# A change to a kernel

A Trainium2 kernel in raw Bass. Each change is traced through the code before it is run; then its result is given, and at the end why.

## The inputs

From the reference program:

~~~python
kernel_name = 'mk_xattn_ffn_d1_seqx_r8_934b3d'
~~~

The reference program's inputs, by name, type and shape:

~~~text
x: float32 [64, 64, 128]
ctx_1024: float32 [64, 64, 128]
L0_xattn_Wq: float32 [128, 128]
L0_xattn_bq: float32 [128]
L0_xattn_Wk: float32 [128, 128]
L0_xattn_bk: float32 [128]
L0_xattn_Wv: float32 [128, 128]
L0_xattn_bv: float32 [128]
L0_xattn_Wo: float32 [128, 128]
L0_xattn_bo: float32 [128]
L0_ffn_shared_w1: float32 [256, 128]
L0_ffn_shared_w2: float32 [128, 256]
L0_ffn_expert_w1: float32 [8, 256, 128]
L0_ffn_expert_w2: float32 [8, 128, 256]
L0_ffn_router_w: float32 [8, 128]
L0_ffn_ln_gamma: float32 [128]
L0_ffn_ln_beta: float32 [128]
~~~

## The kernel

This version passes the check below. Parts that the changes do not touch are left out, as marked.

~~~python
from contextlib import ExitStack
import concourse.bass as bass
from concourse import mybir
ALU = mybir.AluOpType
ACT = mybir.ActivationFunctionType
X = mybir.AxisListType.X
F32 = mybir.dt.float32
F16 = mybir.dt.float16
BF16 = mybir.dt.bfloat16
I32 = mybir.dt.int32
P = 128
D = 128
S = 64
HEADS, HD = 16, 8
QUADS = HEADS // 4
TILE = 128
CH = 256
NB = CH // S
EXPERTS = 8
FE = 256
BLOCKS = EXPERTS + 1
LN_EPS = 1e-5
VW = HD + 1
LNE = 4.1588830833596715
ROW = 2 * D + 4
GATE, TOKEN = 2 * D, 2 * D + 1
def block_program(nc, x_in, ctx_in, wts_in, ffn_in, out):
    TOKENS = out.shape[0]
    NCH = TOKENS // CH
    NT = TOKENS // TILE
    SLOTS = -(-((TOKENS + EXPERTS * (TILE - 1)) // TILE) // 8) * 8
    STEPS = SLOTS // 2
    ROWBUFS = 6
    assert (STEPS - 8) % ROWBUFS == 0
# ... lines 35 to 41 stand in the diff
            return stack.enter_context(nc.sbuf_tensor(name, shape, dt))
        def sem(name):
            return stack.enter_context(nc.semaphore(name))
# ... lines 45 to 56 left out
        w_abs = sb("w_abs", [P, WB, 2, FE])
# ... lines 58 to 60 left out
        ones = sb("ones", [P, P])
        thr1 = sb("thr1", [P, WB, FE])
        thr2 = sb("thr2", [P, WB, D])
        s1 = sb("s1", [P, BLOCKS * 2])
# ... lines 65 to 68 left out
        x_all = sb("x_all", [P, NCH, 2, D])
        c_t = sb("c_t", [P, NCH, CH])
        x_res = sb("x_res", [P, 2, 2, D])
# ... lines 72 to 75 left out
        negmean = sb("negmean", [P, 2, 2])
        nmr = sb("nmr", [P, 2, 2])
        minus_half = sb("minus_half", [P, 2])
# ... lines 79 to 86 stand in the diff
        sel = sb("sel", [P, HEADS // 2, 2, S], BF16)
        e_t = sb("e_t", [P, 2, 2, 4, 2, S])
        rden = sb("rden", [P, HEADS])
        attn = sb("attn", [P, 2, 2, HEADS, HD])
        attnT = sb("attnT", [P, CH])
# ... lines 92 to 108 left out
        before = sb("before", [P, P], BF16)
# ... lines 110 to 148 left out
        banks = [stack.enter_context(nc.psum_tensor(f"bank{i}", [P, 512], F32)) for i in range(8)]
        A = banks[0:2]
        ST = banks[2:4]
        AV = banks[4]
        M0, M1, M2 = banks[5:8]
        XT = (banks[0], banks[7])
        F1 = ((banks[1], banks[2]), (banks[3], banks[4]))
        YY = (banks[5], banks[6])
        wts_loaded = sem("wts_loaded")
# ... lines 158 to 165 stand in the diff
        rows_free = sem("rows_free")
        out_stored = [sem("out_stored0"), sem("out_stored1")]
        consts = sem("consts")
        k_zeroed = sem("k_zeroed")
# ... lines 170 to 172 left out
        w_abs_done = sem("w_abs_done")
        w_sums_done = sem("w_sums_done")
        thr_done = sem("thr_done")
        weights_done = sem("weights_done")
# ... lines 177 to 183 left out
        q_lo_done, k_lo_done = sem("q_lo_done"), sem("k_lo_done")
        v_done = sem("v_done")
        a_done = [sem("a_done0"), sem("a_done1")]
        max_done = [sem("max_done0"), sem("max_done1")]
        negmax_turned = sem("negmax_turned")
        negmaxT_ready = sem("negmaxT_ready")
        st_done = [sem("st_done0"), sem("st_done1")]
        e_done = [sem("e_done0"), sem("e_done1")]
        av_done = sem("av_done")
        rden_done = sem("rden_done")
        attn_done = sem("attn_done")
        attn_turned = sem("attn_turned")
        attnT_ready = sem("attnT_ready")
# ... lines 197 to 205 left out
        shifted_done = sem("shifted_done")
# ... lines 207 to 209 left out
        dest_done = sem("dest_done")
# ... lines 211 to 230 left out
        g32_done = sem("g32_done")
        f2_done = sem("f2_done")
        parts_done = sem("parts_done")
# ... lines 234 to 244 stand in the diff
            return M1[64 * hp:64 * hp + 64, 0:CH].rearrange("p (x d) -> p x d", d=HD)
        def v_part(r, hp, lo=0, hi=HD):
            return v_t[64 * hp:64 * hp + 64, r].rearrange("p b pr hp d -> p hp (b pr) d")[:, hp, :, lo:hi]
        def has(j):
            return 0 <= j < NCH
        GROUPS = ((0, 1), (1, 4), (4, 8), (8, NCH))
# ... lines 251 to 262 left out
        def _(sp):
            def load_x(g):
                lo, hi = GROUPS[g]
                sp.dma_start(x_all[:, lo:hi].rearrange("p c t d -> p (c t d)"), x_in[:, lo * CH:hi * CH]).then_inc(x_loaded[g], 16)
            def load_c(g):
                lo, hi = GROUPS[g]
                sp.dma_start(c_t[:, lo:hi].rearrange("p c n -> p (c n)"), ctx_in[:, lo * CH:hi * CH]).then_inc(c_loaded[g], 16)
            def load_ffn_weights(g):
                sp.dma_start(w_in[:, 3 * g:3 * g + 3].rearrange("p e l f -> p (e l f)"),
                             ffn_in[:, 3 * g * 2 * FE:(3 * g + 3) * 2 * FE]).then_inc(ffn_w_loaded[g], 16)
            load_x(0)
            sp.dma_start(wts[:, :], wts_in).then_inc(wts_loaded, 16)
            load_c(0)
# ... lines 276 to 309 stand in the diff
                    sp.dma_start(by_expert[e * TOKENS:e * TOKENS + TILE], zeros[:, :]).then_inc(region_cleared, 16)
            def body(c, r, k):
                if k == 0:
                    load_x(3)
                    load_c(3)
# ... lines 315 to 324 stand in the diff
            sp.wait_ge(scattered[1], NCH * 16)
            def body(u, m, k):
                if k >= 2:
                    sp.wait_ge(h_turned, u - 1)
                    carry_waits(sp)
                sp.wait_ge(rows_free, u + 1)
                carry_waits(sp)
                for i in range(2):
                    row = sp.value_load(tab[0:1, 0, bass.ds(u * 2 + i, 1)], min_val=0, max_val=EXPERTS * TOKENS - TILE)
                    sp.dma_start(in_rows[:, m, i, :], by_expert[bass.ds(row, TILE), :]).then_inc(rows_loaded[m % 2], 16)
            steps(sp, body)
            for r in range(2):
                sp.wait_ge(out_stored[r], STEPS * 16)
        @block.gpsimd
        def _(pool):
# ... lines 340 to 364 left out
            for o, pat, base, cm in iotas:
                last = nc.gpsimd.iota(o, pattern=pat, base=base, channel_multiplier=cm, allow_small_or_imprecise_dtypes=True)
            last.then_inc(consts, 1)
            def x_scale(c, r, k):
                pool.wait_ge(stats_done, c + 1)
                if k >= 2:
                    pool.wait_ge(xn_ready, c - 1)
                nc.gpsimd.tensor_tensor(rstd[:, r], veps[:, r], minus_half[:, :], ALU.pow).then_inc(rstd_done, 1)
                pool.wait_ge(rstd_done, c * 2 + 1)
# ... lines 374 to 383 stand in the diff
                if k >= 1:
                    pool.wait_ge(n2_done, c * 2)
# ... lines 386 to 439 left out
        def _(pe):
            mm, tr = nc.tensor.matmul, nc.tensor.transpose
            def turn_x(c, r, k):
# ... lines 443 to 445 left out
                for i in range(2):
                    last = tr(M0[:, i * P:(i + 1) * P], xn[:, r, i, :], ident[:, :])
                last.then_inc(x_turned, 1)
            def proj_q(c, r):
                pe.wait_ge(xT_ready, c + 1)
                mm(M0[:, 0:CH], wT[:, 0, :], xT[:, r, :], start=True, stop=True).then_inc(q_proj, 1)
            def proj_k(c, k, before_it):
                pe.wait_ge(c_loaded[group_of(k)], 16)
                before_it()
                mm(M1[:, 0:CH], wT[:, 1, :], c_t[:, c], start=True, stop=True).then_inc(k_proj, 1)
            def proj_v(c, before_it):
                before_it()
                for b in range(NB):
                    src = c_t[:, c, b * S:(b + 1) * S]
                    for hp in range(2):
# ... lines 461 to 476 stand in the diff
                before_it()
# ... lines 478 to 484 stand in the diff
                for pr in range(4):
                    pair = 4 * hh + pr
                    q, m = pair // 2, (pair % 2) * 2
                    mm(ST[hh][:, pr * 128:(pr + 1) * 128], sel[:, pair].rearrange("p a b -> p (a b)"), negmaxT[:, i, :],
                       start=True, stop=False, skip_group_check=True)
# ... lines 490 to 496 stand in the diff
                for hh in range(2):
                    pe.wait_ge(e_done[hh], T + 1)
                pe.wait_ge(v_done, T // 2 * 2 + 2)
                if T >= 1:
                    pe.wait_ge(attn_done, T)
                for pair in range(HEADS // 2):
                    for b in range(2):
                        last = mm(AV[64 * b:64 * b + 64, pair * 2 * VW:(pair + 1) * 2 * VW], e_t[:, i, pair // 4, pair % 4, b, :],
                                  v_t[:, r, 2 * i + b, pair].rearrange("p a b -> p (a b)"), start=True, stop=True,
                                  skip_group_check=True)
                last.then_inc(av_done, 1)
            def turn_attn(c, r, before_it):
                pe.wait_ge(attn_done, (c + 1) * 2)
                before_it()
                carry_waits(pe)
                for i in range(2):
                    last = tr(M1[:, i * P:(i + 1) * P], attn[:, r, i].rearrange("p a b -> p (a b)"), ident[:, :])
                last.then_inc(attn_turned, 1)
            def proj_o(c, before_it):
                pe.wait_ge(attnT_ready, c + 1)
                before_it()
                for i in range(2):
                    last = mm(M0[:, i * P:(i + 1) * P], attnT[:, i * P:(i + 1) * P], woT[:, :], start=True, stop=True)
                last.then_inc(y_done, 1)
            def turn_n2(c, r, before_it):
                pe.wait_ge(n2_done, (c + 1) * 2)
                before_it()
                for i in range(2):
                    last = tr(M1[:, i * P:(i + 1) * P], rows[:, r, i, 0:D], ident[:, :])
                last.then_inc(n2_turned, 1)
            def route(c, before_it):
                pe.wait_ge(hT_ready, c + 1)
                before_it()
                for i in range(2):
                    last = mm(M2[:, i * EXPERTS:(i + 1) * EXPERTS], hT32[:, i * TILE:(i + 1) * TILE], rwT[:, :],
                              start=True, stop=True)
                last.then_inc(logits_done, 1)
            def count(c, k, before_it):
                pe.wait_ge(onehot_done, c + 1)
                if k >= 3:
                    pe.wait_ge(seen_done, c)
                before_it()
                mm(M2[:, 0:EXPERTS], before[:, :], onehot_b[:, 0, :], start=True, stop=False)
                mm(M2[:, 0:EXPERTS], ones_b[:, :], seen[:, :], start=False, stop=True)
                mm(M2[:, EXPERTS:2 * EXPERTS], before[:, :], onehot_b[:, 1, :], start=True, stop=False)
# ... lines 542 to 547 stand in the diff
                for n in range(2):
                    mm(bank[:, FE:FE + D], ones[:, :], w_abs[:, e % WB, 1, n * D:(n + 1) * D], start=(n == 0), stop=(n == 1),
                       skip_group_check=True)
                for n in range(2):
                    last = mm(bank[:, FE + D + n:FE + D + n + 1], w_abs[:, e % WB, 0, n * P:(n + 1) * P], ones[:, 0:1], start=True, stop=True,
                              skip_group_check=True)
                last.then_inc(w_sums_done, 1)
# ... lines 555 to 562 left out
            proj_k(1, 1, lambda: pe.wait_ge(k_lo_done, 1))
            mm(M2[:, 0:D], bv_col[:, 0:1].to_broadcast([P, P]), woT[:, :], start=True, stop=True).then_inc(bv_proj, 1)
            for e in range(3):
                sums(e, (ST[0], ST[1], AV)[e])
            proj_v(0, lambda: (pe.wait_ge(q_lo_done, 2), pe.wait_ge(k_lo_done, 2)))
            turn_x(2, 0, 2)
            proj_q(2, 0)
            proj_k(2, 2, lambda: pe.wait_ge(v_done, 2))
            for e in range(3, 6):
# ... lines 572 to 638 stand in the diff
            mm(M2[:, 0:EXPERTS], ones_b[:, :], seen[:, :], start=True, stop=True).then_inc(counts_done, 1)
            pe.wait_ge(attn_done, NT)
            def experts_of(u):
                return [pe.value_load(tab[0:1, 1, bass.ds(u * 2 + i, 1)], min_val=0, max_val=EXPERTS - 1) for i in range(2)]
            def turn_h(u, m, k):
                r = m % 2
                pe.wait_ge(rows_loaded[m % 2], twos(u, m % 2, 0) * 2)
                if k >= 2:
                    pe.wait_ge(h32_done, u - 1)
                for i in range(2):
                    last = tr(XT[r][:, i * TILE:(i + 1) * TILE], in_rows[:, m, i, 0:D], ident[:, :])
                last.then_inc(h_turned, 1)
            def layer1(u, r, k, experts):
# ... lines 652 to 654 left out
                for c in range(2):
                    for n, h in enumerate((h_hi, h_lo)):
                        last = mm(F1[r][0][:, c * CH:(c + 1) * CH], t1[:, 0, c, :], h[:, r, :], start=(n == 0), stop=(n == 1))
                last.then_inc(f1_done, 1)
                for i, e in enumerate(experts):
                    for c in range(2):
                        for n, h in enumerate((h_hi, h_lo)):
                            last = mm(F1[r][1][:, c * CH + i * TILE:c * CH + (i + 1) * TILE],
# ... lines 663 to 665 left out
            def layer2(u, r, k, experts):
                if k >= 2:
                    pe.wait_ge(o_done, u - 1)
                for w in range(2):
                    pe.wait_ge(g32_done, u * 2 + 1 + w)
                    for i, e in enumerate(experts):
                        o = YY[r][:, (2 * w + i) * D:(2 * w + i + 1) * D]
                        for c in range(2):
                            wt = t2[:, 0, c, :] if w == 0 else t2[:, bass.ds(e + 1, 1), c, :].rearrange("p a b -> p (a b)")
                            last = mm(o, g32[:, r, w, c, i * TILE:(i + 1) * TILE], wt, start=(c == 0), stop=(c == 1))
# ... lines 676 to 693 left out
        def _(act):
            fn = nc.scalar.activation
            def normalise(c, r, k):
# ... lines 697 to 699 left out
                for i in range(2):
                    last = fn(xn[:, r, i, :], x_all[:, c, i, :], ACT.Identity, bias=nmr[:, r, i:i + 1], scale=rstd[:, r, i:i + 1])
                last.then_inc(xn_ready, 1)
            def keep_xT(c, r, k):
                act.wait_ge(x_turned, c + 1)
                if k >= 2:
                    act.wait_ge(q_proj, c - 1)
                fn(xT[:, r, :], M0[:, 0:CH], ACT.Copy).then_inc(xT_ready, 1)
            def abs_and_sign(e):
                act.wait_ge(ffn_w_loaded[e // 3], 16)
                if e >= WB:
                    act.wait_ge(w_sums_done, e - WB + 1)
                    act.wait_ge(weights_done, e - WB + 1)
                fn(w_abs[:, e % WB].rearrange("p a b -> p (a b)"), w_in[:, e].rearrange("p a b -> p (a b)"), ACT.Abs)
                fn(w_sign[:, e % WB].rearrange("p a b -> p (a b)"), w_in[:, e].rearrange("p a b -> p (a b)"), ACT.Sign).then_inc(w_abs_done, 1)
            def q_hi(c, r, k):
                act.wait_ge(q_proj, c + 1)
# ... lines 717 to 728 stand in the diff
                if k >= 2:
                    act.wait_ge(av_done, (c - 1) * 2)
                for hp in range(2):
                    fn(v_part(r, hp), v_sums(hp), ACT.Copy).then_inc(v_done, 1)
            def keep_negmaxT(T, i, k):
                act.wait_ge(negmax_turned, T + 1)
                if k >= 1:
                    for hh in range(2):
                        act.wait_ge(st_done[hh], T - 1)
                fn(negmaxT[:, i, :], M2[:, :].bitcast(BF16)[:, 0:P], ACT.Copy).then_inc(negmaxT_ready, 1)
            def exponentials(T, i, k, hh):
                act.wait_ge(st_done[hh], T + 1)
                if k >= 2:
                    act.wait_ge(av_done, T - 1)
                fn(e_t[:, i, hh].rearrange("p a b c -> p (a b c)"), ST[hh][:, :], ACT.Exp, bias=lne_col, scale=SCALE).then_inc(e_done[hh], 1)
            def keep_attnT(c):
                act.wait_ge(attn_turned, c + 1)
                fn(attnT[:, :], M1[:, 0:CH], ACT.Copy).then_inc(attnT_ready, 1)
            def keep_hT(c):
                act.wait_ge(n2_turned, c + 1)
                fn(hT32[:, :], M1[:, 0:CH], ACT.Identity, bias=ln_col[:, 1:2], scale=ln_col[:, 0:1]).then_inc(hT_ready, 1)
# ... lines 750 to 759 left out
            for e in range(3):
                abs_and_sign(e)
            keep_v(0, 0, 0)
            normalise(2, 0, 2)
            keep_xT(2, 0, 2)
            q_hi(2, 0, 2)
            k_hi(2, 0, 2)
            for e in range(3, 6):
                abs_and_sign(e)
# ... lines 769 to 803 stand in the diff
                if k >= 2:
                    act.wait_ge(h_done, u - 1)
                fn(h32[:, r, :], XT[r][:, 0:CH], ACT.Identity, bias=ln_col[:, 1:2], scale=ln_col[:, 0:1]).then_inc(h32_done, 1)
            def silus(u, r, k, experts):
# ... lines 808 to 810 left out
                for c in range(2):
                    last = fn(g32[:, r, 0, c, :], F1[r][0][:, c * CH:(c + 1) * CH], ACT.Silu, scale=s1[:, c:c + 1])
                last.then_inc(g32_done, 1)
                act.wait_ge(f1_done, u * 2 + 2)
                for i, e in enumerate(experts):
                    for c in range(2):
                        last = fn(g32[:, r, 1, c, i * TILE:(i + 1) * TILE], F1[r][1][:, c * CH + i * TILE:c * CH + (i + 1) * TILE],
# ... lines 818 to 829 left out
        def _(dve):
# ... lines 831 to 845 left out
            def x_moments(c, r, k):
                dve.wait_ge(x_loaded[group_of(k)], 16)
                for i in range(2):
                    v.bn_stats(stats[:, i, :], x_all[:, c, i, :]).then_inc(st_chain, 1)
            def x_aggregate(c, r, k):
                if k >= 2:
                    dve.wait_ge(rstd_done, (c - 1) * 2)
                for i in range(2):
                    dve.wait_ge(st_chain, c * 4 + 1 + i)
                    carry_waits(dve)
                    v.bn_aggr(mv[:, r, i, :], stats[:, i, :]).then_inc(st_chain, 1)
            def x_eps(c, r):
                dve.wait_ge(st_chain, c * 4 + 4)
                v.tensor_scalar(negmean[:, r], mv[:, r, :, 0], -1.0, None, ALU.mult)
                v.tensor_scalar(veps[:, r], mv[:, r, :, 1], LN_EPS, None, ALU.add).then_inc(stats_done, 1)
# ... lines 861 to 864 left out
            def q_lo(c, r):
                dve.wait_ge(q_hi_done, c + 1)
                v.scalar_tensor_tensor(qk_hl[:, r, 0, 1, :], M0[:, 0:CH], b_col[:, 0:1], qk_hl[:, r, 0, 0, :],
                                       ALU.add, ALU.subtract).then_inc(q_lo_done, 1)
            def k_lo(c, r):
                dve.wait_ge(k_hi_done, c + 1)
                v.scalar_tensor_tensor(qk_hl[:, r, 1, 1, :], M1[:, 0:CH], b_col[:, 1:2], qk_hl[:, r, 1, 0, :],
                                       ALU.add, ALU.subtract).then_inc(k_lo_done, 1)
            def maxima(T, i, k, hh):
                dve.wait_ge(a_done[hh], T + 1)
                if k >= 1:
                    dve.wait_ge(negmax_turned, T - 1)
                v.tensor_reduce(negmax[:, i, 8 * hh:8 * hh + 8], A[hh][:, :].rearrange("p (a b) -> p a b", b=S),
                                X, ALU.max, negate=True).then_inc(max_done[hh], 1)
# ... lines 879 to 907 left out
            def normalise2(c, r):
                dve.wait_ge(rstd2_done, c + 1)
                for i in range(2):
                    v.tensor_scalar(rows[:, r, i, 0:D], rows[:, r, i, D:2 * D], mv2[:, i, 0:1], rstd2[:, i:i + 1],
                                    ALU.subtract, ALU.mult).then_inc(n2_done, 1)
# ... lines 913 to 934 left out
            def gate_sum(c):
                dve.wait_ge(expo_done, c + 1)
                v.tensor_reduce(expsum[:, :], expo[:], X, ALU.add).then_inc(gate_chain, 1)
            def gate(c, r):
                dve.wait_ge(gate_chain, c + 1)
                v.reciprocal(rows[:, r, :, GATE], expsum[:, :]).then_inc(row_done, 1)
            def place_pick(c):
                dve.wait_ge(pos_done, c + 1)
                v.tensor_tensor(pos8m[:], M2[:, 0:2 * EXPERTS].rearrange("p (a b) -> p a b", a=2), onehot_b[:],
                                ALU.mult).then_inc(place_chain, 1)
            def place_rows(c, r):
                dve.wait_ge(place_chain, c + 1)
                with nc.allow_low_precision(reason="whole numbers below 2 ** 24"):
                    v.tensor_reduce(dest[:, r, :], pos8m[:], X, ALU.add).then_inc(dest_done, 1)
# ... lines 949 to 959 stand in the diff
                dve.wait_ge(w_abs_done, e + 1)
                if e >= 2:
                    dve.wait_ge(weights_done, e - 1)
                over1, over2 = w_over[:, o, 0, :], w_over[:, o, 1, :].rearrange("p (c d) -> p c d", d=D)
                sign2 = w_sign[:, j, 1, :].rearrange("p (c d) -> p c d", d=D)
                rows2 = thr2[:, j, :].unsqueeze(1).to_broadcast([P, 2, D])
                v.tensor_tensor(over2, w_abs[:, j, 1, :].rearrange("p (c d) -> p c d", d=D), rows2, ALU.is_gt).then_inc(chain, 1)
                v.tensor_tensor(over1, w_abs[:, j, 0, :], thr1[:, j, :], ALU.is_gt).then_inc(chain, 1)
                dve.wait_ge(chain, n[0] + 1)
                v.scalar_tensor_tensor(w2_two[:, o], over2, 2.0, sign2, ALU.mult, ALU.mult).then_inc(chain, 1)
# ... lines 970 to 984 left out
            v.tensor_tensor(b_row[:, :], M2[:, 0:D], bo_row[:, :], ALU.add).then_inc(bo_ready, 1)
            for e in range(3):
                thresholds(e, (ST[0], ST[1], AV)[e])
            q_lo(2, 0)
            k_lo(2, 0)
            quantise(0)
            for e in range(3, 6):
                thresholds(e, (ST[0], ST[1], AV)[e - 3])
            for half in range(2):
# ... lines 994 to 1053 stand in the diff
            dve.wait_ge(counts_done, 1)
            then(v.tensor_tensor(cnt[:, :], M2[:, 0:EXPERTS], region8[:, :], ALU.subtract))
            then(v.tensor_tensor(over[:], cnt[:, :].unsqueeze(2).to_broadcast([P, EXPERTS, NT]), thr[:], ALU.is_gt))
            then(v.tensor_reduce(tiles8[:, :], over[:], X, ALU.add))
            then(v.tensor_tensor(prod8[:], tiles8[:, :].unsqueeze(1).to_broadcast([P, EXPERTS, EXPERTS]), tri8[:], ALU.mult))
            v.tensor_tensor(next8[:, 0:EXPERTS - 1], cnt[:, 1:EXPERTS], cnt[:, 0:EXPERTS - 1], ALU.subtract)
            v.tensor_scalar(next8[:, EXPERTS - 1:EXPERTS], cnt[:, EXPERTS - 1:EXPERTS], -1.0, None, ALU.mult)
# ... lines 1061 to 1087 left out
            def finish_rows(u, m, k):
# ... lines 1089 to 1093 left out
                for i in range(2):
                    v.scalar_tensor_tensor(o_part[:, i, :], YY[r][:, (2 + i) * D:(3 + i) * D], in_rows[:, m, i, GATE:GATE + 1],
                                           in_rows[:, m, i, D:2 * D], ALU.mult, ALU.add).then_inc(part_done, 1)
                v.scalar_tensor_tensor(o_idx_f[:, :], in_rows[:, m, :, TOKEN], -NOWHERE, valid[:, bass.ds(u * 2, 2)],
                                       ALU.add, ALU.mult).then_inc(o_chain, 1)
                dve.wait_ge(part_done, u * 2 + 2)
                if k >= 2:
                    dve.wait_ge(out_stored[r], twos(u, r, -2) * 2)
                v.tensor_tensor(o_rows[:, r], YY[r][:, 0:2 * D].rearrange("p (a b) -> p a b", a=2), o_part[:],
# ... lines 1103 to 1105 left out
            def body(u, m, k):
                r = m % 2
                if k + 1 < STEPS:
# ... lines 1109 to 1115 stand in the diff
            finish_rows(STEPS - 1, (STEPS - 1) % ROWBUFS, STEPS - 1)
WTS = 5 * P + 13
def kernel(**inputs):
# ... lines 1119 to 1144 left out
~~~

## The check

Each version is built for the chip and then run in the instruction-level simulator with its race detector on. The run must end, and the outputs must be finite and agree with the reference within bounds. A version can fail by a data race, a semaphore race, a deadlock, NaN or inf, wrong values, a read of memory that it has not written, or a refusal by the build. The simulator fills memory that was never written with NaN and refuses most reads of bytes that still belong to an earlier tile. The race detector takes semaphore waits and drains, with what follows from them, as order. Queue order serves between TensorE's matmuls and transposes, except in the row-tile case below; on another engine it does not order a compute instruction's write after an earlier compute instruction's read, whatever the distance. It also counts as data races, when nothing orders them, two engines on one PSUM bank and 32-partition quadrant, reads included; two matmuls from different row tiles of one tiling mode into one bank and quadrant; and two Pool instructions in which different Q7 cores both read or both write the same 16 partitions, the cores being counted from each operand's start partition. A wait on an engine's compute instruction covers its earlier compute instructions. Most reads of SBUF or PSUM bytes last written under another tensor's name are refused, padding included.

## Change 1, to the kernel above

~~~diff
--- before.py
+++ after.py
@@ -35,7 +35,8 @@
     NOWHERE = float(2 * TOKENS)
     SCALE = float(HD) ** -0.5
     WB = 6
-    qk_dram = nc.dram_tensor("qk_terms", (2, 2, 4, 4, 32, CH), F16).ap()
+    SLOTS3 = 3
+    qk_dram = nc.dram_tensor("qk_terms", (SLOTS3, 2, 4, 4, 32, CH), F16).ap()
     by_expert = nc.dram_tensor("rows_by_expert", (EXPERTS * TOKENS, ROW), F32).ap()
     with ExitStack() as stack:
         def sb(name, shape, dt=F32):
@@ -79,8 +80,8 @@
         xn = sb("xn", [P, 2, 2, D])
         xT = sb("xT", [P, 2, CH])
         qk_hl = sb("qk_hl", [P, 2, 2, 2, CH], F16)
-        q_t = sb("q_t", [P, 2, QUADS, CH], F16)
-        k_t = sb("k_t", [P, 2, QUADS, NB, 4, S], F16)
+        q_t = sb("q_t", [P, SLOTS3, QUADS, CH], F16)
+        k_t = sb("k_t", [P, SLOTS3, QUADS, 4, CH], F16)
         v_t = sb("v_t", [P, 2, NB, 2 * QUADS, 2, VW])
         negmax = sb("negmax", [P, 2, P], BF16)
         negmaxT = sb("negmaxT", [P, 2, P], BF16)
@@ -158,8 +159,9 @@
         ffn_w_loaded = [sem(f"ffn_w_loaded{i}") for i in range(3)]
         x_loaded = [sem(f"x_loaded{i}") for i in range(4)]
         c_loaded = [sem(f"c_loaded{i}") for i in range(4)]
-        terms_stored = [sem("terms_stored0"), sem("terms_stored1")]
-        terms_loaded = [sem("terms_loaded0"), sem("terms_loaded1")]
+        q_stored = [sem(f"q_stored{i}") for i in range(SLOTS3)]
+        k_stored = [sem(f"k_stored{i}") for i in range(SLOTS3)]
+        terms_loaded = [sem(f"terms_loaded{i}") for i in range(SLOTS3)]
         region_cleared = sem("region_cleared")
         scattered = [sem("scattered0"), sem("scattered1")]
         rows_loaded = [sem("rows_loaded0"), sem("rows_loaded1")]
@@ -234,11 +236,14 @@
         part_done = sem("part_done")
         o_done = sem("o_done")
         LATE = NCH + 2
+        LATER = {3: 6, 4: 7, 5: 8}
         def chunks(eng, body):
             for c in range(LATE):
                 body(c, c % 2, c)
         def twos(c, r, shift):
             return (c + (shift + 2 - (r + shift) % 2)) * 8
+        def uses(c):
+            return (c // SLOTS3 + 1) * 16
         def carry_waits(eng):
             eng.sem_inc(carried, 1)
         def v_sums(hp):
@@ -276,34 +281,38 @@
             load_x(1)
             load_c(1)
             load_ffn_weights(0)
-            def store_terms(c, r, used):
-                if used:
-                    sp.wait_ge(terms_loaded[r], twos(c, r, -2) * 5)
+            def store_terms(c):
+                s = c % SLOTS3
+                if c >= SLOTS3:
+                    sp.wait_ge(terms_loaded[s], uses(c - SLOTS3) * 5)
                 for qk in range(2):
                     sp.wait_ge((q_lo_done, k_lo_done)[qk], c + 1)
                     carry_waits(sp)
                     for t in range(4):
                         part = t % 2 if qk == 0 else t // 2
-                        sp.dma_start(qk_dram[r, qk, :, t], qk_hl[:, r, qk, part, :]).then_inc(terms_stored[r], 16)
-            def load_terms(c, r, used):
-                sp.wait_ge(terms_stored[r], twos(c, r, 0) * 8)
+                        sp.dma_start(qk_dram[s, qk, :, t], qk_hl[:, c % 2, qk, part, :]).then_inc((q_stored, k_stored)[qk][s], 16)
+            def load_terms(c):
+                s = c % SLOTS3
+                sp.wait_ge(q_stored[s], uses(c) * 4)
+                sp.wait_ge(k_stored[s], uses(c) * 4)
                 carry_waits(sp)
-                if used:
+                if c >= SLOTS3:
                     for hh in range(2):
-                        sp.wait_ge(st_done[hh], (c - 1) * 2)
-                sp.dma_start(q_t[:, r], qk_dram[r, 0].rearrange("m t (d q) n -> (m t d) q n", q=QUADS)).then_inc(terms_loaded[r], 16)
+                        sp.wait_ge(st_done[hh], (c - SLOTS3 + 1) * 2)
+                sp.dma_start(q_t[:, s], qk_dram[s, 0].rearrange("m t (d q) n -> (m t d) q n", q=QUADS)).then_inc(terms_loaded[s], 16)
                 for m in range(4):
-                    sp.dma_start(k_t[32 * m:32 * m + 32, r, :, :, m, :].rearrange("p q b s -> p (q b) s"),
-                                 qk_dram[r, 1, m].rearrange("t (d q) (b s) -> (t d) (q b) s", q=QUADS, s=S)).then_inc(terms_loaded[r], 16)
-            store_terms(0, 0, False)
+                    sp.dma_start(k_t[32 * m:32 * m + 32, s, :, m, :],
+                                 qk_dram[s, 1, m].rearrange("t (d q) n -> (t d) q n", q=QUADS)).then_inc(terms_loaded[s], 16)
+            store_terms(0)
             sp.wait_ge(k_zeroed, 1)
-            load_terms(0, 0, False)
+            load_terms(0)
             load_ffn_weights(1)
-            store_terms(1, 1, False)
-            load_terms(1, 1, False)
+            store_terms(1)
+            sp.wait_ge(k_zeroed, 2)
+            load_terms(1)
             load_x(2)
             load_c(2)
-            store_terms(2, 0, True)
+            store_terms(2)
             sp.wait_ge(vconsts, 1)
             def clear_regions():
                 for e in range(EXPERTS):
@@ -315,10 +324,12 @@
                 if k == 1:
                     clear_regions()
                     load_ffn_weights(2)
+                if has(k + 3):
+                    store_terms(c + 3)
                 if has(k + 2):
-                    load_terms(c + 2, r, True)
-                if has(k + 3):
-                    store_terms(c + 3, 1 - r, True)
+                    if k == 0:
+                        sp.wait_ge(k_zeroed, 3)
+                    load_terms(c + 2)
             chunks(sp, body)
             sp.wait_ge(tab_done, 1)
             sp.wait_ge(scattered[0], NCH * 16)
@@ -374,10 +385,11 @@
                 nc.gpsimd.tensor_tensor(nmr[:, r], negmean[:, r], rstd[:, r], ALU.mult).then_inc(rstd_done, 1)
             for c in range(2):
                 x_scale(c, c, c)
-            nc.gpsimd.memset(k_t[:, 0], 0.0)
+            nc.gpsimd.memset(k_t[:, 0], 0.0).then_inc(k_zeroed, 1)
             nc.gpsimd.memset(k_t[:, 1], 0.0).then_inc(k_zeroed, 1)
             for c in range(2, 4):
                 x_scale(c, c % 2, c)
+            nc.gpsimd.memset(k_t[:, 2], 0.0).then_inc(k_zeroed, 1)
             pool.wait_ge(bo_ready, 1)
             def scale2(c, k):
                 pool.wait_ge(stats2_done, c + 1)
@@ -461,16 +473,16 @@
                         last = mm(M1[64 * hp:64 * hp + 64, b * 64:(b + 1) * 64], src, wT[:, 2, 64 * hp:64 * hp + 64], start=True, stop=True,
                                   skip_group_check=True)
                 last.then_inc(v_proj, 1)
-            def scores_a(T, r, i, hh, k):
-                if k is not None:
-                    pe.wait_ge(terms_loaded[r], k)
+            def scores_a(T, i, hh):
+                s = T // 2 % SLOTS3
+                pe.wait_ge(terms_loaded[s], uses(T // 2) * 5)
                 if T >= 1:
                     pe.wait_ge(max_done[hh], T)
                 for b in range(2):
                     for q in (2 * hh, 2 * hh + 1):
                         t0 = i * TILE + b * S
                         last = mm(A[hh][b * S:(b + 1) * S, (q % 2) * 256:(q % 2 + 1) * 256],
-                                  q_t[:, r, q, t0:t0 + S], k_t[:, r, q, 2 * i + b].rearrange("p m s -> p (m s)"), start=True, stop=True,
+                                  q_t[:, s, q, t0:t0 + S], k_t[:, s, q, :, t0:t0 + S], start=True, stop=True,
                                   skip_group_check=True)
                 last.then_inc(a_done[hh], 1)
             def turn_negmax(T, i, before_it):
@@ -478,7 +490,8 @@
                 for hh in range(2):
                     pe.wait_ge(max_done[hh], T + 1)
                 tr(M2[:, :].bitcast(BF16)[:, 0:P], negmax[:, i, :], identb[:, :]).then_inc(negmax_turned, 1)
-            def scores_st(T, r, i, hh):
+            def scores_st(T, i, hh):
+                s = T // 2 % SLOTS3
                 pe.wait_ge(negmaxT_ready, T + 1)
                 if T >= 1:
                     pe.wait_ge(e_done[hh], T)
@@ -490,7 +503,7 @@
                     for b in range(2):
                         t0 = i * TILE + b * S
                         last = mm(ST[hh][:, pr * 128 + b * S:pr * 128 + (b + 1) * S],
-                                  k_t[:, r, q, 2 * i + b, m:m + 2, :].rearrange("p m s -> p (m s)"), q_t[:, r, q, t0:t0 + S],
+                                  k_t[:, s, q, m:m + 2, t0:t0 + S], q_t[:, s, q, t0:t0 + S],
                                   start=False, stop=True, skip_group_check=True)
                 last.then_inc(st_done[hh], 1)
             def attend(T, r, i):
@@ -542,6 +555,17 @@
                 mm(M2[:, EXPERTS:2 * EXPERTS], ones_b[:, :], onehot_b[:, 0, :], start=False, stop=False)
                 mm(M2[:, EXPERTS:2 * EXPERTS], ones_b[:, :], seen[:, :], start=False, stop=True).then_inc(pos_done, 1)
             nothing = lambda: None
+            def late_sums(e):
+                pe.wait_ge(w_abs_done, e + 1)
+                pe.wait_ge(thr_done, e)
+                mm(M2[:, 64:64 + FE], ones[:, :], w_abs[:, e % WB, 0, :], start=True, stop=True, skip_group_check=True)
+                for n in range(2):
+                    mm(M2[:, 64 + FE:64 + FE + D], ones[:, :], w_abs[:, e % WB, 1, n * D:(n + 1) * D], start=(n == 0), stop=(n == 1),
+                       skip_group_check=True)
+                for n in range(2):
+                    last = mm(M2[:, 64 + FE + D + n:64 + FE + D + n + 1], w_abs[:, e % WB, 0, n * P:(n + 1) * P], ones[:, 0:1],
+                              start=True, stop=True, skip_group_check=True)
+                last.then_inc(w_sums_done, 1)
             def sums(e, bank):
                 pe.wait_ge(w_abs_done, e + 1)
                 mm(bank[:, 0:FE], ones[:, :], w_abs[:, e % WB, 0, :], start=True, stop=True, skip_group_check=True)
@@ -572,67 +596,64 @@
                 pe.wait_ge(thr_done, e - 2)
                 sums(e, (ST[0], ST[1], AV)[e - 3])
             pe.wait_ge(bo_ready, 1)
-            scores_a(0, 0, 0, 0, 80)
-            scores_a(0, 0, 0, 1, None)
+            scores_a(0, 0, 0)
+            scores_a(0, 0, 1)
             turn_negmax(0, 0, nothing)
             pe.wait_ge(thr_done, 6)
             def body(c, r, k):
-                if has(k):
-                    scores_a(c * 2 + 1, r, 1, 0, None)
-                if has(k + 1):
-                    proj_v(c + 1, lambda: pe.wait_ge(attnT_ready, c - 1) if has(k - 2)
-                           else pe.wait_ge(k_lo_done, c + 3))
                 if has(k - 1):
                     attend(c * 2 - 1, 1 - r, 1)
-                if has(k):
-                    scores_a(c * 2 + 1, r, 1, 1, None)
-                    scores_st(c * 2, r, 0, 1)
-                    scores_st(c * 2, r, 0, 0)
-                    turn_negmax(c * 2 + 1, 1, lambda: pe.wait_ge(dest_done, c - 2) if has(k - 3)
-                                else pe.wait_ge(negmaxT_ready, c * 2 + 1))
-                if has(k + 1):
-                    scores_a(c * 2 + 2, 1 - r, 0, 1, twos(c, r, 1) * 5)
                 if has(k + 3):
                     if k < 2:
                         pe.wait_ge(q_lo_done, c + 3)
                     turn_x(c + 3, 1 - r, k + 3)
+                if has(k + 1):
+                    proj_v(c + 1, lambda: pe.wait_ge(attnT_ready, c - 1) if has(k - 2)
+                           else pe.wait_ge(k_lo_done, c + 3))
+                if has(k):
+                    scores_a(c * 2 + 1, 1, 0)
+                if has(k + 3):
+                    proj_q(c + 3, 1 - r)
+                if has(k):
+                    scores_st(c * 2, 0, 1)
                 if has(k - 2):
                     turn_n2(c - 2, r, lambda: pe.wait_ge(v_done, (c + 2) * 2) if has(k + 1)
                             else pe.wait_ge(attnT_ready, c - 1))
+                if has(k):
+                    scores_a(c * 2 + 1, 1, 1)
+                    scores_st(c * 2, 0, 0)
                 if has(k + 3):
                     proj_k(c + 3, k + 3, lambda: pe.wait_ge(hT_ready, c - 1) if has(k - 2)
                            else pe.wait_ge(v_done, (c + 2) * 2))
-                    proj_q(c + 3, 1 - r)
-                if has(k):
-                    scores_st(c * 2 + 1, r, 1, 1)
-                if has(k + 1):
-                    scores_a(c * 2 + 2, 1 - r, 0, 0, None)
                 if has(k - 2):
-                    route(c - 2, lambda: pe.wait_ge(negmaxT_ready, c * 2 + 2) if has(k)
+                    route(c - 2, lambda: pe.wait_ge(negmaxT_ready, c * 2 + 1) if has(k)
                           else pe.wait_ge(dest_done, c - 2))
+                if has(k):
+                    attend(c * 2, r, 0)
+                    turn_negmax(c * 2 + 1, 1, lambda: pe.wait_ge(shifted_done, c - 1) if has(k - 2)
+                                else pe.wait_ge(negmaxT_ready, c * 2 + 1))
                 if has(k - 1):
                     turn_attn(c - 1, 1 - r, lambda: pe.wait_ge(k_lo_done, c + 4) if has(k + 3)
                               else pe.wait_ge(hT_ready, c - 1) if has(k - 2)
                               else pe.wait_ge(v_done, (c + 2) * 2))
-                if has(k):
-                    attend(c * 2, r, 0)
+                if has(k - 2):
+                    count(c - 2, k, lambda: pe.wait_ge(negmaxT_ready, c * 2 + 2) if has(k)
+                          else pe.wait_ge(shifted_done, c - 1))
                 if has(k + 1):
-                    turn_negmax(c * 2 + 2, 0, lambda: pe.wait_ge(shifted_done, c - 1) if has(k - 2)
-                                else pe.wait_ge(negmaxT_ready, c * 2 + 2))
+                    scores_a(c * 2 + 2, 0, 1)
+                    scores_a(c * 2 + 2, 0, 0)
+                if has(k):
+                    scores_st(c * 2 + 1, 1, 1)
                 if has(k - 1):
                     proj_o(c - 1, lambda: pe.wait_ge(q_lo_done, c + 4) if has(k + 3)
                            else pe.wait_ge(x2_done, c - 1))
                 if has(k):
-                    scores_st(c * 2 + 1, r, 1, 0)
-                if has(k - 2):
-                    count(c - 2, k, lambda: pe.wait_ge(negmaxT_ready, c * 2 + 3) if has(k + 1)
-                          else pe.wait_ge(shifted_done, c - 1))
-                if k == NCH:
-                    for hh in range(2):
-                        pe.wait_ge(max_done[hh], NT)
-                        pe.wait_ge(e_done[hh], NT)
-                    for e in range(6, 9):
-                        sums(e, (A[0], A[1], ST[0])[e - 6])
+                    scores_st(c * 2 + 1, 1, 0)
+                if has(k + 1):
+                    turn_negmax(c * 2 + 2, 0, lambda: pe.wait_ge(dest_done, c - 1) if has(k - 2)
+                                else pe.wait_ge(negmaxT_ready, c * 2 + 2))
+                if k in LATER:
+                    late_sums(LATER[k])
             chunks(pe, body)
             pe.wait_ge(seen_done, NCH)
             pe.wait_ge(dest_done, NCH)
@@ -717,12 +738,12 @@
                 if k == 0:
                     act.wait_ge(wts_loaded, 16)
                 if k >= 2:
-                    act.wait_ge(terms_stored[r], twos(c, r, -2) * 8)
+                    act.wait_ge(q_stored[(c - 2) % SLOTS3], uses(c - 2) * 4)
                 fn(qk_hl[:, r, 0, 0, :], M0[:, 0:CH], ACT.Identity, bias=b_col[:, 0:1]).then_inc(q_hi_done, 1)
             def k_hi(c, r, k):
                 act.wait_ge(k_proj, c + 1)
                 if k >= 2:
-                    act.wait_ge(terms_stored[r], twos(c, r, -2) * 8)
+                    act.wait_ge(k_stored[(c - 2) % SLOTS3], uses(c - 2) * 4)
                 fn(qk_hl[:, r, 1, 0, :], M1[:, 0:CH], ACT.Identity, bias=b_col[:, 1:2]).then_inc(k_hi_done, 1)
             def keep_v(c, r, k):
                 act.wait_ge(v_proj, c + 1)
@@ -769,35 +790,37 @@
             keep_negmaxT(0, 0, 0)
             normalise(3, 1, 3)
             def body(c, r, k):
+                if has(k + 3):
+                    keep_xT(c + 3, 1 - r, k + 3)
                 if has(k + 1):
                     keep_v(c + 1, 1 - r, k + 1)
+                if has(k + 3):
+                    q_hi(c + 3, 1 - r, k + 3)
+                if has(k - 2):
+                    keep_hT(c - 2)
                 if has(k):
                     exponentials(c * 2, 0, 2 * k, 1)
                 if has(k + 3):
-                    keep_xT(c + 3, 1 - r, k + 3)
-                if has(k):
-                    keep_negmaxT(c * 2 + 1, 1, k)
+                    k_hi(c + 3, 1 - r, k + 3)
+                if has(k):
                     exponentials(c * 2, 0, 2 * k, 0)
-                if has(k - 2):
-                    keep_hT(c - 2)
-                if has(k + 3):
-                    k_hi(c + 3, 1 - r, k + 3)
-                    q_hi(c + 3, 1 - r, k + 3)
-                if has(k - 1):
-                    keep_attnT(c - 1)
-                if has(k + 1):
-                    keep_negmaxT(c * 2 + 2, 0, k + 1)
                 if has(k - 2):
                     act.wait_ge(shifted_done, c - 1)
                     fn(expo[:], shifted[:], ACT.Exp).then_inc(expo_done, 1)
+                if has(k):
+                    keep_negmaxT(c * 2 + 1, 1, k)
+                if has(k - 1):
+                    keep_attnT(c - 1)
+                if has(k):
+                    exponentials(c * 2 + 1, 1, 2 * k + 1, 1)
                 if has(k + 4):
                     normalise(c + 4, r, k + 4)
-                if has(k):
-                    exponentials(c * 2 + 1, 1, 2 * k + 1, 1)
+                if has(k + 1):
+                    keep_negmaxT(c * 2 + 2, 0, k + 1)
+                if has(k):
                     exponentials(c * 2 + 1, 1, 2 * k + 1, 0)
-                if k == NCH - 1:
-                    for e in range(6, 9):
-                        abs_and_sign(e)
+                if k + 1 in LATER:
+                    abs_and_sign(LATER[k + 1])
             chunks(act, body)
             def keep_h(u, r, k):
                 act.wait_ge(h_turned, u + 1)
@@ -949,11 +972,16 @@
             def thresholds(e, bank):
                 j = e % WB
                 dve.wait_ge(w_sums_done, e + 1)
-                if e >= WB:
-                    dve.wait_ge(weights_done, e - WB + 1)
                 v.tensor_scalar(thr1[:, j, :], bank[:, 0:FE], 0.5 / D, 0.5e-5, ALU.mult, ALU.max)
                 v.tensor_scalar(s1[:, 2 * e:2 * e + 2], bank[:, FE + D:FE + D + 2], 1.0 / D, 1e-5, ALU.mult, ALU.max)
                 v.tensor_scalar(thr2[:, j, :], bank[:, FE:FE + D], 0.5 / FE, 0.5e-5, ALU.mult, ALU.max).then_inc(thr_done, 1)
+            def late_thresholds(e):
+                j = e % WB
+                dve.wait_ge(w_sums_done, e + 1)
+                dve.wait_ge(weights_done, e - WB + 1)
+                v.tensor_scalar(thr1[:, j, :], M2[:, 64:64 + FE], 0.5 / D, 0.5e-5, ALU.mult, ALU.max)
+                v.tensor_scalar(s1[:, 2 * e:2 * e + 2], M2[:, 64 + FE + D:64 + FE + D + 2], 1.0 / D, 1e-5, ALU.mult, ALU.max)
+                v.tensor_scalar(thr2[:, j, :], M2[:, 64 + FE:64 + FE + D], 0.5 / FE, 0.5e-5, ALU.mult, ALU.max).then_inc(thr_done, 1)
             def quantise(e):
                 j, o = e % WB, e % 2
                 dve.wait_ge(thr_done, e + 1)
@@ -994,60 +1022,57 @@
                 maxima(0, 0, 0, half)
             quantised = {0: (1, 2), 1: (3, 4), 2: (5,)}
             def body(c, r, k):
-                if has(k):
-                    maxima(c * 2 + 1, 1, k, 0)
-                    maxima(c * 2 + 1, 1, k, 1)
-                if has(k + 4):
-                    x_moments(c + 4, r, k + 4)
-                    x_aggregate(c + 4, r, k + 4)
-                    x_eps(c + 4, r)
-                if has(k - 2):
-                    normalise2(c - 2, r)
                 if has(k - 1):
                     denominators(c * 2 - 1)
                     if k - 1 >= 2:
                         dve.wait_ge(attn_turned, c - 2)
                     divide(c * 2 - 1, 1 - r, 1)
-                if has(k + 1):
-                    maxima(c * 2 + 2, 0, k + 1, 1)
+                if has(k + 4):
+                    x_moments(c + 4, r, k + 4)
+                if has(k - 2):
+                    normalise2(c - 2, r)
+                if has(k + 4):
+                    x_aggregate(c + 4, r, k + 4)
+                    x_eps(c + 4, r)
                 if has(k + 3):
-                    k_lo(c + 3, 1 - r)
-                if has(k + 1):
-                    maxima(c * 2 + 2, 0, k + 1, 0)
-                for e in quantised.get(k, ()):
-                    quantise(e)
-                if k == NCH + 1:
-                    for e in range(6, 9):
-                        thresholds(e, (A[0], A[1], ST[0])[e - 6])
-                    quantise(6)
-                    quantise(7)
+                    q_lo(c + 3, 1 - r)
+                if has(k):
+                    maxima(c * 2 + 1, 1, k, 0)
+                    maxima(c * 2 + 1, 1, k, 1)
                 if has(k - 2):
                     pick_top(c - 2)
                     pick_shift(c - 2, k - 2)
                     pick_rank(c - 2)
                 if has(k + 3):
-                    q_lo(c + 3, 1 - r)
+                    k_lo(c + 3, 1 - r)
                 if has(k - 2):
                     pick_first(c - 2)
                     pick_onehot(c - 2, k - 2)
+                    gate_sum(c - 2)
                 if has(k):
                     denominators(c * 2)
+                if has(k - 2):
+                    gate(c - 2, r)
+                if has(k):
                     if k >= 2:
                         dve.wait_ge(attn_turned, c - 1)
                     divide(c * 2, r, 0)
                 if has(k - 2):
-                    gate_sum(c - 2)
+                    place_pick(c - 2)
+                    place_rows(c - 2, r)
+                if has(k + 1):
+                    maxima(c * 2 + 2, 0, k + 1, 1)
+                    maxima(c * 2 + 2, 0, k + 1, 0)
                 if has(k - 1):
                     residual(c - 1, 1 - r, k - 1)
                     moments2(c - 1, 1 - r)
                     aggregate2(c - 1, k - 1)
-                if has(k - 2):
-                    gate(c - 2, r)
-                if has(k - 1):
                     variance2(c - 1)
-                if has(k - 2):
-                    place_pick(c - 2)
-                    place_rows(c - 2, r)
+                for e in quantised.get(k, ()):
+                    quantise(e)
+                if k in LATER:
+                    late_thresholds(LATER[k])
+                    quantise(LATER[k])
             chunks(dve, body)
             row8 = lambda a: a.unsqueeze(1).to_broadcast([P, SLOTS, EXPERTS])
             col8 = lambda a: a.unsqueeze(2).to_broadcast([P, SLOTS, EXPERTS])
@@ -1109,7 +1134,6 @@
                     split_h(u + 1, 1 - r, k + 1)
                 if k >= 1:
                     finish_rows(u - 1, (m + ROWBUFS - 1) % ROWBUFS, k - 1)
-            quantise(8)
             dve.wait_ge(tab_done, 1)
             split_h(0, 0, 0)
             steps(dve, body)
~~~

### Trace

1. Hunks in order.
- `qk_dram`, `q_t` and `k_t` go from two slots to three, and `k_t` becomes [quad, member, CH].
- `terms_stored` splits into `q_stored` and `k_stored`; `terms_loaded` gets three entries.
- `LATER = {3: 6, 4: 7, 5: 8}` and `uses(c)` are added.
- SP `store_terms`/`load_terms` are rewritten, and the store of c+3 now precedes the load of c+2.
- Pool zeroes three `k_t` slots, each with a `k_zeroed` increment.
- `scores_a`/`scores_st` index slot `T // 2 % SLOTS3`.
- `late_sums` writes M2 columns 64 to 449.
- The PE, ACT and DVE loop bodies are reordered.
- `q_hi` and `k_hi` wait on the split semaphores.
- `late_thresholds` reads M2; experts 6 to 8 move into trips 3, 4, 5; the trailing `quantise(8)` goes.

2. Slot counts. Chunk 0 gives `uses(0)=16`; four q stores reach 64 = `uses*4`, and five loads reach 80 = `uses*5`. Chunk 3 is slot 0 again, with uses 32: 128 and 160. `store_terms(3)` waits `terms_loaded[0] >= 80`, so all five DRAM reads of chunk 0 have landed. `load_terms(3)` waits `st_done[hh] >= 2`, which is T=1, the last reader of slot 0. The slots close.

3. Does the zeroing of `k_t` precede every load? Waits are `k_zeroed` 1, 2 and 3 before loads 0, 1 and 2. Pool's third memset follows `x_scale(3)`, which needs `xn_ready >= 2`, raised in the ACT prologue. Pool does not wait for `bo_ready` first. Every slot is zeroed before its first load.

4. `qk_hl` reuse. `q_hi(3)` waits `q_stored[1] >= 64`, and `k_hi(3)` waits `k_stored[1] >= 64`. Each is the full count for the half it overwrites; `q_lo` and `k_lo` follow their hi steps by semaphore. Those waits hold the reuse.

5. Shapes. `k_t[:, s, q, :, t0:t0 + S]` is 4 by 64, 256 columns, as the output slice; `m:m + 2` gives 128 stationary columns. The load target is [32, q, n] on both sides. The `k_t` byte count per slot is unchanged (4·4·256·2 = 8192), and q adds 2048. Total growth is 10 KiB a partition; the full space sum cannot be formed from the printed lines.

6. Deadlock, trip 0. PE runs `turn_x(3)`, `proj_v(1)`, `scores_a(1,1,0)`, `proj_q(3)` (ACT `keep_xT(3)` leads its body), `scores_st(0,0,1)`, the other two score groups, then `proj_k(3)` on `v_done >= 4`. ACT reaches `keep_v(1)` second. `attend(0)` needs both `e_done`; the hh=0 exponential follows `k_hi(3)`, whose `proj_k(3)` is earlier on PE. `turn_negmax(2)` needs `max_done` 3, and DVE issues maxima(2) after `divide(0)`, which needs `av_done` 1. No cycle.

7. Deadlock, trip 5. `turn_n2(3)` needs DVE `normalise2(3)`, behind only `denominators(9)` and `divide(9)`. `route(3)` needs `negmaxT_ready >= 11`, from trip 4. `turn_negmax(11)` needs `shifted_done >= 4`. `count(3)` needs `negmaxT_ready >= 12`, met by ACT after the `expo` step. DVE `gate_sum(3)` waits for that same `expo`, which sits behind exponentials already fed. `place_pick(3)` waits for `pos_done` before maxima(12), and PE counts before `scores_a(12)`. `proj_o(4)` precedes residual(4). The order runs through.

8. Late weight inputs. ACT issues `abs_and_sign(6)` at the end of trip 2 (`k + 1 in LATER`), needing `ffn_w_loaded[2]` (SP issues it in trip 1), `w_sums_done >= 1` and `weights_done >= 1`. The prologue supplies the last two. `late_sums(6)` then needs `w_abs_done >= 7` and `thr_done >= 6`; both can be met before PE ends trip 3.

9. Who else uses M2 at the end of trip 3? PE issues `turn_negmax(8, 0, ...)`, a bf16 transpose into fp32 columns 0 to 63, then `late_sums(6)` at once, all partitions, columns 64 to 449 of the same bank. ACT's reader is `keep_negmaxT(8)`, which waits `negmax_turned >= 9` and copies `M2[:, :].bitcast(BF16)[:, 0:P]`. Is the matmul held until that read ends? `negmaxT_ready >= 9`, or a wait on a later ACT compute instruction, would give that, directly or through another engine that had waited for it.

10. Waits of `late_sums(6)`: `w_abs_done >= 7` is raised by ACT at the end of its trip 2, before `keep_negmaxT(8)` in trip 3. `thr_done >= 6` dates from the prologue. Earlier in the trip, `count(1)` and `scores_st(7, ...)` need `negmaxT_ready` only at 8, T=7. `turn_negmax(8)` itself waits `max_done[hh] >= 9` and `dest_done >= 2`, both from DVE. None follows ACT's read of T=8. The hazard is sharp in time too: the transpose's completion releases ACT just as PE proceeds.

11. Do disjoint columns excuse it? No. The Trainium skill's PSUM page says two engines on one bank and 32-partition quadrant collide even at different addresses, reads included, and the check counts that. Trips 4 and 5 repeat it with T=10 and T=12: `w_abs_done` 8 and 9 come from the previous ACT trip, and `thr_done` 7 and 8 come from DVE.

12. The other side of the bank: DVE `late_thresholds(6)` reads M2 at its trip 3 end. PE's next M2 write is `route(2)` in trip 4, after `hT_ready >= 3`. That rests on `turn_n2(2)` and DVE `normalise2(2)`, which DVE issues after the thresholds. A wait on it covers them, so this pair closes.

13. M0: `turn_x(c+3)` now comes early, after the previous trip's `proj_o`. Its printed condition covers only k < 2; its further waits are on lines left out, so no claim is made.

14. Weighing. The slot rotation, counts and loop order hold. The one missing order is between `late_sums` and `keep_negmaxT(c*2+2)` on M2, first at trip 3. No printed wait closes it, so the forecast is a PSUM bank data race between a PE write and an ACT read.

Verdict before the run: it fails with a data race (chance of passing: 5 in 100).

### Result

The version was refused by the build.

~~~text
AssertionError: matmul: the stationary operand (lhsT) lowers to [[12288, 128], [256, 2], [1, 64]], which must be a [K, M] pattern with exactly one free dimension (got 3 dims including the partition dim); slice or rearrange lhsT so its free dims merge (the compiler back end: "RHS AP can only have one free dimension")
  line 657, in _: chunks(pe, body)
  line 242, in chunks: body(c, c % 2, c)
  line 618, in body: scores_st(c * 2, 0, 1)
  line 505, in scores_st: last = mm(ST[hh][:, pr * 128 + b * S:pr * 128 + (b + 1) * S],
~~~

## Trying a fix

The message refuses the stationary operand of `scores_st`, first reached by `scores_st(c * 2, 0, 1)`. Change 1 made `k_t` [slot, quad, 4, CH], so `k_t[:, s, q, m:m + 2, t0:t0 + S]` steps 256 between two members and 1 over 64 columns. Those runs cannot merge; 12288 is the partition row, 3·4·4·256. With members inside each block, `m:m + 2` is one run of 2·64 = 128. A repair needs that order in the allocation, the load, and both score readers; splitting the matmul would cost more lines. The three slots stay. No other printed stationary operand has this form. Independently, steps 9 to 11 found `late_sums` unordered after `keep_negmaxT(c * 2 + 2)` on M2; it needs `negmaxT_ready >= c * 2 + 3`, so that wait is supplied too.

~~~diff
--- before.py
+++ after.py
@@ -82,5 +82,5 @@
         qk_hl = sb("qk_hl", [P, 2, 2, 2, CH], F16)
         q_t = sb("q_t", [P, SLOTS3, QUADS, CH], F16)
-        k_t = sb("k_t", [P, SLOTS3, QUADS, 4, CH], F16)
+        k_t = sb("k_t", [P, SLOTS3, QUADS, NB, 4, S], F16)
         v_t = sb("v_t", [P, 2, NB, 2 * QUADS, 2, VW])
         negmax = sb("negmax", [P, 2, P], BF16)
@@ -302,6 +302,6 @@
                 sp.dma_start(q_t[:, s], qk_dram[s, 0].rearrange("m t (d q) n -> (m t d) q n", q=QUADS)).then_inc(terms_loaded[s], 16)
                 for m in range(4):
-                    sp.dma_start(k_t[32 * m:32 * m + 32, s, :, m, :],
-                                 qk_dram[s, 1, m].rearrange("t (d q) n -> (t d) q n", q=QUADS)).then_inc(terms_loaded[s], 16)
+                    sp.dma_start(k_t[32 * m:32 * m + 32, s, :, :, m, :].rearrange("p q b s -> p (q b) s"),
+                                 qk_dram[s, 1, m].rearrange("t (d q) (b s) -> (t d) (q b) s", q=QUADS, s=S)).then_inc(terms_loaded[s], 16)
             store_terms(0)
             sp.wait_ge(k_zeroed, 1)
@@ -483,5 +483,5 @@
                         t0 = i * TILE + b * S
                         last = mm(A[hh][b * S:(b + 1) * S, (q % 2) * 256:(q % 2 + 1) * 256],
-                                  q_t[:, s, q, t0:t0 + S], k_t[:, s, q, :, t0:t0 + S], start=True, stop=True,
+                                  q_t[:, s, q, t0:t0 + S], k_t[:, s, q, 2 * i + b].rearrange("p m s -> p (m s)"), start=True, stop=True,
                                   skip_group_check=True)
                 last.then_inc(a_done[hh], 1)
@@ -504,5 +504,5 @@
                         t0 = i * TILE + b * S
                         last = mm(ST[hh][:, pr * 128 + b * S:pr * 128 + (b + 1) * S],
-                                  k_t[:, s, q, m:m + 2, t0:t0 + S], q_t[:, s, q, t0:t0 + S],
+                                  k_t[:, s, q, 2 * i + b, m:m + 2, :].rearrange("p m s -> p (m s)"), q_t[:, s, q, t0:t0 + S],
                                   start=False, stop=True, skip_group_check=True)
                 last.then_inc(st_done[hh], 1)
@@ -654,4 +654,5 @@
                                 else pe.wait_ge(negmaxT_ready, c * 2 + 2))
                 if k in LATER:
+                    pe.wait_ge(negmaxT_ready, c * 2 + 3)
                     late_sums(LATER[k])
             chunks(pe, body)
~~~

The stationary operand becomes one run of 128 columns, and the load fills the same members in block order. Bytes per slot, DMA counts and semaphore totals stay. The new PE wait cannot close a cycle: `keep_negmaxT(c * 2 + 2)` needs only the transpose and score groups issued earlier. The main risk is another fault that the build refusal hid, above all on M0, where `turn_x` now runs early and its further waits are left out. Chance of passing: 66 in 100.

The patched version passed the check.

The run confirms that the block-major `k_t` builds and that this version passes, though not run on a chip. The patch cures the operand and gives up the change's `[4, CH]` order; three slots stay. The added wait gives up overlap of `late_sums` with the ACT copy; no run tested it alone. The forecast's "needs only the transpose and score groups issued earlier" is false: `normalise(c + 4, r, k + 4)` also precedes that copy on ACT, and its waits are on lines left out. The try's "splitting the matmul would cost more lines" does not hold either: two matmuls with 64 stationary columns each would touch only the one call in `scores_st` and could keep the `[4, CH]` order. That repair was not run.

## Why change 1 failed

The rule that decides the case comes from the message: a stationary operand must have exactly one free dimension once its dimensions are merged. The prologue's `scores_a` calls had already been accepted with two free dimensions on the moving operand, so the limit met here is on the stationary side. Before the change, keeping the members together inside each block protected `scores_st`.

On a chip. The build refuses this version, so no program exists and nothing reaches a chip.

The trace in hindsight. Step 5 went wrong. It said "`m:m + 2` gives 128 stationary columns" and counted elements only. It never wrote out the strides or asked whether the two free dimensions merge. The diff showed the clue: the removed line flattened the operand with `rearrange("p m s -> p (m s)")`, and the new one drops the flattening.

Step 7's "behind only" is too strong: DVE also issues `x_moments(c + 4, r, k + 4)` before `normalise2` where `has(k + 4)` holds. Its wait is on `x_loaded`, so it adds no visible cycle.

The M2 hazard of steps 9 to 11 survives a recount: `late_sums(6)` has no printed wait after `keep_negmaxT(8)` in the failing version. The refusal came before any race could be seen, and the patched version already carries the wait, so no run showed this race.

To carry over. When a change reorders the dimensions of a tile that feeds `matmul`, write the step and count of each free dimension of the stationary slice and check that they merge into one. A dropped `rearrange` that used to flatten that operand is the place to look.
